# A change to a kernel

A Trainium2 kernel in Tile for eight cores. Each change is traced through the code before it is run; then its result is given, and at the end why.

## The inputs

From the reference program:

~~~python
kernel_name = 'mk_seq_preln_d1_jaxref_r4_7b0c52'
~~~

The reference program's inputs, by name, type and shape, before any split over the cores:

~~~text
L0_attn_x: bfloat16 [2, 2048, 256]
L0_attn_Wq: bfloat16 [256, 256]
L0_attn_Wk: bfloat16 [256, 256]
L0_attn_Wv: bfloat16 [256, 256]
L0_attn_Wb: bfloat16 [256, 4]
L0_attn_conv_q: bfloat16 [256, 1, 4]
L0_attn_conv_k: bfloat16 [256, 1, 4]
L0_attn_conv_v: bfloat16 [256, 1, 4]
L0_attn_g: bfloat16 [64]
L0_attn_Wo: bfloat16 [256, 256]
L0_ffn_centroids: bfloat16 [8, 256]
L0_ffn_routing_bias: bfloat16 [8]
L0_ffn_Wfc_r: bfloat16 [8, 1024, 256]
L0_ffn_Wproj_r: bfloat16 [8, 256, 1024]
L0_ffn_Wfc_sh: bfloat16 [2, 1024, 256]
L0_ffn_Wproj_sh: bfloat16 [2, 256, 1024]
~~~

## The kernel

This version passes the check below. Parts that the changes do not touch are left out, as marked.

~~~python
import numpy as np
import ml_dtypes
import concourse.bass as bass
from concourse import mybir
from concourse.libnrt import PhysicalAddress
from concourse.replica_groups import get_dma_mask_from_physical, logical_to_physical_core_id
AF = mybir.ActivationFunctionType
ALU = mybir.AluOpType
AX = mybir.AxisListType
BF = mybir.dt.bfloat16
F32 = mybir.dt.float32
GROUPS = [list(range(8))]
def input_shard_spec():
    c8 = ("core_a", "core_b", "hbm")
    return {
        "L0_attn_x": ("core_a", ("core_b", "hbm"), None),
        "L0_ffn_Wfc_r": (c8, None, None),
        "L0_ffn_Wproj_r": (c8, None, None),
        "L0_ffn_Wfc_sh": ("core_a", ("core_b", "hbm"), None),
        "L0_ffn_Wproj_sh": ("core_a", None, ("core_b", "hbm")),
    }
def _consts():
    i = np.arange(128)
    I, J = i[:, None], i[None, :]
# ... lines 25 to 40 left out
    c["iota1"] = np.tile(np.arange(1, 65), (128, 1))
    c["iota65"] = np.tile(np.arange(65, 129), (128, 1))
    c["io8"] = np.tile(np.arange(8), (128, 4))
    c["seg"] = np.tile((np.arange(32) % 4 != 0).astype(float)[None, :], (128, 1))
# ... lines 45 to 47 left out
    c["pini"] = np.tile(np.repeat([1.0, 0.0], 16)[None, :], (128, 1))
# ... lines 49 to 73 left out
def kernel(tc, ins, outs):
# ... lines 75 to 82 left out
    ):
        _n = [0]
        TAGS = {"ksq": "s1", "Ysb": "s1", "xn": "s2", "Pk": "s2", "diag": "s3", "lr0": "s3", "qkvT": "s4", "lr1": "s4"}
        KEEP = ("x", "pc", "cst", "idt", "xf", "xfb", "xfT", "cent", "rb", "mv2", "rs2", "cT", "s_pj", "ob", "acc", "g_sh", "g_fc0", "g_fc1", "g_pj0", "g_pj1")
        at_cm = tc.sbuf_pool(name="at", bufs=1)
        at = at_cm.__enter__()
        def T(shape, dt=BF, name="t"):
            _n[0] += 1
            return (sb if name in KEEP else at).tile(shape, dt, name=f"{name}_{_n[0]}", tag=TAGS.get(name, f"{name}_{_n[0]}"))
        def P(shape, dt=F32):
            _n[0] += 1
            return pp.tile(shape, dt, name=f"ps_{_n[0]}", tag="b")
        def H(shape, dt=F32):
            _n[0] += 1
            return pp.tile(shape, dt, name=f"ph_{_n[0]}", tag="b")
        E = mybir.EngineType
# ... lines 99 to 110 left out
        cw_b = T([128, 3, 2, 4], BF, "cwb")
        wqkv = T([128, 3, 2, 256], BF, "wqkv")
        pc = T([128, 72], F32, "pc")
        wb = T([128, 2, 4], BF, "wb")
# ... lines 115 to 123 left out
        def ld_cw(i, q):
            q.dma_start(out=cw_b[:, i], in_=ins["L0_attn_conv_" + "qkv"[i]][:, :, :].rearrange("(k p) o j -> p k (o j)", p=128))
        def ld_w(i, q):
            q.dma_start(out=wqkv[:, i], in_=ins["L0_attn_W" + "qkv"[i]][:, :].rearrange("(k p) c -> p k c", p=128))
        nc.scalar.preload_act_table_set("abs_reciprocal_sqrt_and_small")
        nc.sync.dma_start(out=x_sb[:, 3], in_=x[384:512, :])
        nc.scalar.dma_start(out=x_sb[:, 0:3], in_=x[0:384, :].rearrange("(t p) d -> p t d", p=128))
        nc.sync.dma_start(out=idt[:], in_=cdram[:, 0:128])
        ld_w(1, nc.scalar)
        ld_cw(1, nc.sync)
        ld_cw(2, nc.sync)
        ld_w(2, nc.sync)
        ld_cw(0, nc.sync)
        ld_w(0, nc.sync)
        nc.sync.dma_start(out=wb[:], in_=ins["L0_attn_Wb"][:, :].rearrange("(k p) c -> p k c", p=128))
        pid = nc.sync.partition_id()
        nc.sync.dma_start(out=pc[:], in_=pdram[:, :][bass.ds(pid * 128, 128), :])
        def late_loads():
            nc.sync.dma_start(out=fs_n[:], in_=ins["L0_ffn_Wfc_sh"][0].rearrange("(t p) d -> p t d", p=128))
            nc.sync.dma_start(out=ps_n[:], in_=ins["L0_ffn_Wproj_sh"][0].rearrange("(t p) f -> p t f", p=128))
            nc.sync.dma_start(out=fr_n[:], in_=ins["L0_ffn_Wfc_r"][0].rearrange("(t p) d -> p t d", p=128))
            nc.sync.dma_start(out=cst[:, 128:], in_=cdram[:, 128:])
            for h in range(2):
                nc.sync.dma_start(out=g_b[64 * h:64 * h + 64, :], in_=ins["L0_attn_g"][:].unsqueeze(1))
            nc.sync.dma_start(out=wo_b[:], in_=ins["L0_attn_Wo"][:, :].rearrange("(k p) c -> p k c", p=128))
            nc.sync.dma_start(out=cent[:], in_=ins["L0_ffn_centroids"][:, :])
            nc.sync.dma_start(out=rb_b[:], in_=ins["L0_ffn_routing_bias"][:].partition_broadcast(128))
            nc.sync.dma_start(out=pr_n[:], in_=ins["L0_ffn_Wproj_r"][0].rearrange("(t p) f -> p t f", p=128))
        def C(k):
            o, w = coff[k]
            return cst[:, o:o + w]
        ident = idt[:]
        def warm(n, cols=512, wps=None):
            wps = P([128, 512]) if wps is None else wps
            for i in range(n):
                nc.tensor.matmul(wps[:, 0:cols], wsrc[:, 0:128], wsrc[:, 0:cols], start=True, stop=True)
        warm(9)
        def cp(eng, out, in_):
            if eng is nc.scalar:
                eng.copy(out, in_)
            else:
                eng.tensor_copy(out, in_)
        I32 = mybir.dt.int32
        def rsqrt_ops(out, xin, n, iters=2):
            y, g, r = (T([128, n], F32, "nr_" + c)[:] for c in "ygr")
            V = nc.vector
            ops = [lambda: V.tensor_scalar(y.bitcast(I32), xin.bitcast(I32), -0.5, 0x5F3759DF, ALU.mult, ALU.add),
                   lambda: V.tensor_tensor(g, xin, y, ALU.mult)]
            for it in range(iters):
                o = out if it == iters - 1 else y
                ops.append(lambda: V.scalar_tensor_tensor(r, g, -0.5, y, ALU.mult, ALU.mult))
                if it < iters - 1:
                    ops.append(lambda: V.scalar_tensor_tensor(g, r, 1.5, g, ALU.add, ALU.mult))
                ops.append(lambda o=o: V.scalar_tensor_tensor(o, r, 1.5, y, ALU.add, ALU.mult))
            return iter(ops)
        diag = T([128, 3, 2, 4, 128], BF, "diag")
        def diag_pool(i, ct):
            n = len(ct)
            nc.gpsimd.tensor_tensor(diag[:, i, ct[0]:ct[-1] + 1].rearrange("p a b c -> p (a b) c"),
                                    ident.unsqueeze(1).to_broadcast([128, 4 * n, 128]),
                                    cw_b[:, i, ct[0]:ct[-1] + 1].rearrange("p a b -> p (a b)").unsqueeze(2).to_broadcast([128, 4 * n, 128]),
                                    ALU.mult)
        st = T([128, 4, 6], F32, "st")
        rs = T([128, 4], F32, "rs")
        xn = T([128, 4, 256], BF, "xn")
        xnT = T([128, 2, 516], BF, "xnT")
        hal = T([128, 8, 256], BF, "hal")
        hsel = T([128, 8, 3], BF, "hsel")
        pts = [H([128, 2, 128], BF) for t in range(4)]
        def xnT_t(t, eng):
            for k in range(2):
                nc.tensor.transpose(pts[t][:, k], xn[:, t, k * 128:k * 128 + 128], ident)
            cp(eng, xnT[:, :, 4 + 128 * t:132 + 128 * t], pts[t][:])
        def ln1(t):
            nc.vector.tensor_scalar(xn[:, t], x_sb[:, t], mv[:, t, 0:1], rs[:, t:t + 1], ALU.subtract, ALU.mult)
        def rstd(sl):
            nc.scalar.activation(rs[:, sl], mv[:, sl, 1], AF.Abs_reciprocal_sqrt, bias=eps[:, 0:1])
        nc.vector.bn_stats(st[:, 3], x_sb[:, 3])
        nc.vector.bn_aggr(mv[:, 3], st[:, 3])
        rstd(slice(3, 4))
        nc.vector.bn_stats(st[:, 2], x_sb[:, 2])
        ln1(3)
        nc.vector.bn_aggr(mv[:, 2], st[:, 2])
        rstd(slice(2, 3))
        nc.vector.bn_stats(st[:, 0], x_sb[:, 0])
        nc.vector.bn_stats(st[:, 1], x_sb[:, 1])
        ln1(2)
        nc.vector.bn_aggr(mv[:, 0], st[:, 0])
        nc.vector.bn_aggr(mv[:, 1], st[:, 1])
        xnT_t(3, nc.scalar)
        rstd(slice(0, 2))
        tc.keep_in_program_order(nc.scalar.preload_act_table_set("silu_and_others"))
        xnT_t(2, nc.vector)
        ln1(0)
        ln1(1)
        with tc.collective(replica_groups=GROUPS, shared_outs=[hal[:]], sems=1) as cc:
            (recv,) = cc.sems
            cc.remote_dma_broadcast_einops(hal[96:128], xn[96:128, 3], remote_sem=recv, repeat="R p f -> S p R f")
            cc.wait_inc(recv, 16, acquire=[hal[:]])
        nc.gpsimd.memset(fs_n[0:1, 0, 0:2], 0.0)
        late_loads()
        diag_pool(1, (0,))
        diag_pool(1, (1,))
        diag_pool(2, (0, 1))
        nc.gpsimd.tensor_copy(hsel[:].rearrange("p r j -> p (r j)"), pc[:, 48:72])
        diag_pool(0, (0, 1))
        s_sh = T([128, 2, 2, 256], BF, "s_sh")
        s_fc = T([128, 2, 1024], BF, "s_fc")
        s_pj = T([128, 8, 256], BF, "s_pj")
        def w_sh(eng):
            pt = P([128, 2, 256], BF)
            for k in range(2):
                for f in range(2):
                    nc.tensor.transpose(pt[:, k, f * 128:f * 128 + 128], fs_n[:, f, k * 128:k * 128 + 128], ident)
            cp(eng, s_sh[:, 0], pt[:])
            pt = P([128, 2, 256], BF)
            for f in range(2):
                for k in range(2):
                    nc.tensor.transpose(pt[:, f, k * 128:k * 128 + 128], ps_n[:, k, f * 128:f * 128 + 128], ident)
            cp(eng, s_sh[:, 1], pt[:])
        def w_fc(k, eng, hs_=range(2)):
            for h in hs_:
                pt = P([128, 4, 128], BF)
                for f in range(4):
                    nc.tensor.transpose(pt[:, f], fr_n[:, 4 * h + f, k * 128:k * 128 + 128], ident)
                cp(eng, s_fc[:, k, h * 512:h * 512 + 512], pt[:].rearrange("p f c -> p (f c)"))
        def w_pj(h, eng):
            pt = P([128, 2, 256], BF)
            for f in range(2):
                for k in range(2):
                    nc.tensor.transpose(pt[:, f, k * 128:k * 128 + 128], pr_n[:, k, (2 * h + f) * 128:(2 * h + f) * 128 + 128], ident)
            cp(eng, s_pj[:, 2 * h:2 * h + 2], pt[:])
        g_sh = T([128, 8, 1024], BF, "g_sh")
        g_fc = [T([128, 8, 1024], BF, "g_fc%d" % k) for k in range(2)]
        g_pj = [T([128, 8, 1024], BF, "g_pj%d" % k) for k in range(2)]
        bc_list = [(g_sh, s_sh[:].rearrange("p a b c -> p (a b c)")),
                   (g_fc[0], s_fc[:, 0]), (g_fc[1], s_fc[:, 1]),
                   (g_pj[0], s_pj[:, 0:4].rearrange("p a b -> p (a b)")),
                   (g_pj[1], s_pj[:, 4:8].rearrange("p a b -> p (a b)"))]
        exd = T([128, 8, 4], F32, "exd")
        cc_cm = tc.collective(replica_groups=GROUPS, shared_outs=[g[:] for g, _ in bc_list] + [exd[:]], sems=6)
        def gather(i, dst, src):
            cc.remote_dma_broadcast_einops(dst[:], src, remote_sem=cc.sems[i], repeat="R p f -> S p R f")
            cc.wait_inc(cc.sems[i], 16, acquire=[dst[:]])
        qkvT = T([128, 3, 2, 516], BF, "qkvT")
        def qkv_mm(i):
            ps = [P([128, 512]) for ct in range(2)]
            for ct in range(2):
                for k in range(2):
                    nc.tensor.matmul(ps[ct][:], wqkv[:, i, k, ct * 128:ct * 128 + 128], xnT[:, k, 4:516],
                                     start=(k == 0), stop=(k == 1))
            return ps
        def qkv_cp(i, ps, ct, eng):
            cp(eng, qkvT[:, i, ct, 4:516], ps[ct][:])
        def qkv_half(i, h):
            ps = []
            for ct in range(2):
                ps.append(P([128, 256]))
                for k in range(2):
                    nc.tensor.matmul(ps[ct][:], wqkv[:, i, k, ct * 128:ct * 128 + 128], xnT[:, k, 4 + 256 * h:260 + 256 * h],
                                     start=(k == 0), stop=(k == 1))
            return ps
        def qkv_half_cp(i, h, ps, ct, eng):
            cp(eng, qkvT[:, i, ct, 4 + 256 * h:260 + 256 * h], ps[ct][:])
        pk_ = qkv_half(1, 1)
        qkv_half_cp(1, 1, pk_, 0, nc.vector)
        qkv_half_cp(1, 1, pk_, 1, nc.vector)
        xnT_t(0, nc.vector)
        xnT_t(1, nc.vector)
        kt = T([128, 4, 256], BF, "kt")
        vt = T([128, 4, 256], BF, "vt")
        qT = T([128, 2, 512], BF, "qT")
        ksq = T([128, 4, 256], BF, "ksq")
        kss = T([128, 16], F32, "kss")
        rk = T([128, 16], F32, "rk")
        beta = T([128, 16], F32, "beta")
        c0, c1, s0, s1 = slice(0, 8), slice(8, 16), slice(0, 2), slice(2, 4)
        def h64(ap):
            return ap.rearrange("p t (h d) -> p (t h) d", h=4)
        def bc(ap, n):
            return ap.unsqueeze(2).to_broadcast([128, n, 64])
        def conv_mm(pk, i, t, cts=range(2)):
            for ct in cts:
                for j in range(4):
                    nc.tensor.matmul(pk[:, ct * 128:ct * 128 + 128],
                                     qkvT[:, i, ct, t * 128 + j + 1:t * 128 + j + 129], diag[:, i, ct, j],
                                     start=(j == 0), stop=(j == 3))
        def conv_k(t):
            pk = P([128, 256])
            conv_mm(pk[:], 1, t)
            nc.scalar.activation(kt[:, t], pk[:], AF.Silu)
        def conv_q(ct, pq, js):
            for j in js:
                nc.tensor.matmul(pq[:], diag[:, 0, ct, j], qkvT[:, 0, ct, j + 1:j + 513], start=(j == 0), stop=(j == 3))
        def silu_q(ct, pq):
            nc.scalar.activation(qT[:, ct], pq[:], AF.Silu)
        def k_sq(t):
            nc.vector.tensor_tensor(ksq[:, t], kt[:, t], kt[:, t], ALU.mult)
        def k_red(t):
            nc.vector.reduce_sum(kss[:, 4 * t:4 * t + 4], ksq[:, t].rearrange("p (h d) -> p h d", h=4), axis=AX.X)
        conv_k(3)
        pk_ = qkv_half(1, 0)
        k_sq(3)
        qkv_half_cp(1, 0, pk_, 0, nc.vector)
        qkv_half_cp(1, 0, pk_, 1, nc.scalar)
        k_red(3)
        conv_k(2)
        k_sq(2)
        k_red(2)
        pv_ = qkv_mm(2)
        qkv_cp(2, pv_, 0, nc.scalar)
        r1 = rsqrt_ops(rk[:, c1], kss[:, c1], 8)
        r0 = rsqrt_ops(rk[:, c0], kss[:, c0], 8)
        def run(it, n):
            for i in range(n):
                next(it)()
        conv_k(1)
        run(r1, 3)
        ph = H([128, 2, 4])
        for k in range(2):
            for r in range(8):
                nc.tensor.matmul(ph[:, k, 0:3], hal[96:128, r, k * 128:k * 128 + 128], hsel[96:128, r], start=(r == 0), stop=(r == 7))
        nc.vector.tensor_copy(xnT[:, :, 1:4], ph[:, :, 0:3])
        run(r1, 1)
        k_sq(1)
        run(r1, 1)
        k_red(1)
        run(r1, 2)
        pb = H([128, 4, 4])
        for t in range(4):
            for k in range(2):
                nc.tensor.matmul(pb[:, t], xnT[:, k, 4 + t * 128:4 + t * 128 + 128], wb[:, k], start=(k == 0), stop=(k == 1))
        nc.scalar.activation(beta[:], pb[:].rearrange("p t h -> p (t h)"), AF.Tanh, scale=0.5)
        ph = H([128, 6, 4])
        for i2 in range(3):
            for ct in range(2):
                for k in range(2):
                    nc.tensor.matmul(ph[:, 2 * i2 + ct, 0:3], wqkv[:, i2, k, ct * 128:ct * 128 + 128], xnT[:, k, 1:4],
                                     start=(k == 0), stop=(k == 1))
        nc.scalar.copy(qkvT[:].rearrange("p i c f -> p (i c) f")[:, :, 1:4], ph[:, :, 0:3])
        conv_k(0)
        qkv_cp(2, pv_, 1, nc.scalar)
        pq_ = qkv_mm(0)
        qkv_cp(0, pq_, 0, nc.scalar)
        w_sh(nc.scalar)
        rkb = T([128, 16], F32, "rkb")
        nc.gpsimd.tensor_scalar(beta[:], beta[:], 0.5, 0.5, ALU.mult, ALU.add)
        kn = T([128, 4, 256], BF, "kn")
        kb = T([128, 4, 256], BF, "kb")
        vb = T([128, 4, 256], BF, "vb")
        knT = T([128, 2, 512], BF, "knT")
        kbT = T([128, 2, 512], BF, "kbT")
        def k_scale(eng, dst, t0, t1, r):
            eng.tensor_tensor(h64(dst[:, t0:t1]), h64(kt[:, t0:t1]), bc(r[:, 4 * t0:4 * t1], 4 * (t1 - t0)), ALU.mult)
        nc.vector.tensor_tensor(rkb[:, c1], rk[:, c1], beta[:, c1], ALU.mult)
        k_scale(nc.gpsimd, kb, 2, 4, rkb)
        k_scale(nc.vector, kn, 3, 4, rk)
        k_scale(nc.vector, kn, 2, 3, rk)
        k_sq(0)
        k_red(0)
        _, (seq0, seqi) = nc.values_load_multi_w_load_instructions(
            pc[0:1, 42:44].bitcast(I32), engines=[E.DVE], min_val=0, max_val=4,
            skip_runtime_bounds_check_because="constants of this kernel")
        run(r0, 3)
        run(r0, 4)
        nc.vector.tensor_tensor(rkb[:, c0], rk[:, c0], beta[:, c0], ALU.mult)
        k_scale(nc.vector, kn, 0, 2, rk)
        k_scale(nc.gpsimd, kb, 0, 1, rkb)
        k_scale(nc.vector, kb, 1, 2, rkb)
        cc = cc_cm.__enter__()
        gather(0, *bc_list[0])
        def H2():
            return H([128, 2, 128])
        def sq(name):
            return [T([128, 2, 128], BF, name + str(s)) for s in range(2)]
        L8, L8T, G, o8T, o16 = sq("L8"), sq("L8T"), sq("G"), sq("o8T"), sq("o16")
        AA = []
        M2 = lambda ap: ap.unsqueeze(1).to_broadcast([128, 2, 128])
        SO = (1, 0)
        pv1 = P([128, 2, 256])
        pq0 = P([128, 512])
        def k_tr(src, dst, s, eng):
            pt = H([128, 2, 2, 128], BF)
            for t2 in range(2):
                for ct in range(2):
                    nc.tensor.transpose(pt[:, ct, t2], src[:, 2 * s + t2, ct * 128:ct * 128 + 128], ident)
            cp(eng, dst[:, :, 256 * s:256 * s + 256], pt[:].rearrange("p c t k -> p c (t k)"))
        conv_mm(pv1[:, 1], 2, 3)
        conv_q(0, pq0, (0, 1, 2))
        k_tr(kn, knT, 1, nc.scalar)
        conv_q(0, pq0, (3,))
        conv_mm(pv1[:, 0], 2, 2, (0,))
        k_tr(kb, kbT, 1, nc.scalar)
        conv_mm(pv1[:, 0], 2, 2, (1,))
        k_tr(kn, knT, 0, nc.scalar)
        silu_q(0, pq0)
        k_tr(kb, kbT, 0, nc.vector)
        AA = {}
        for s in SO:
            pAT, pA = H2(), H2()
            for t2 in range(2):
                sl = slice(s * 256 + t2 * 128, s * 256 + t2 * 128 + 128)
                for ct in range(2):
                    nc.tensor.matmul(pAT[:, t2], knT[:, ct, sl], kbT[:, ct, sl], start=(ct == 0), stop=(ct == 1))
            for t2 in range(2):
                sl = slice(s * 256 + t2 * 128, s * 256 + t2 * 128 + 128)
                for ct in range(2):
                    nc.tensor.matmul(pA[:, t2], kbT[:, ct, sl], knT[:, ct, sl], start=(ct == 0), stop=(ct == 1))
            nc.vector.tensor_tensor(L8T[s][:], pAT[:], M2(C("nu8")), ALU.mult)
            nc.vector.tensor_tensor(L8[s][:], pA[:], M2(C("nl8")), ALU.mult)
            Ac, ATc = T([128, 2, 128], BF, "Ac%d" % s), T([128, 2, 128], BF, "ATc%d" % s)
            nc.scalar.copy(ATc[:], pAT[:])
            if s == SO[0]:
                nc.scalar.copy(Ac[:], pA[:])
            AA[s] = (ATc, Ac)
        for s in SO:
            nc.gpsimd.tensor_tensor(G[s][:], L8[s][:], M2(ident), ALU.add)
        for s in SO:
            nc.gpsimd.tensor_tensor(o8T[s][:], AA[s][0][:], M2(C("off8t")), ALU.mult)
        def mm(out, l, r, first=True):
            for t in range(2):
                nc.tensor.matmul(out[:, t], l[:, t], r[:, t], start=first, stop=first or t == 1)
        def stage(d1, t1, d2=None, t2=None, add1=None, add2=None, fill=None):
            ps = {}
            for s in SO:
                ps[s] = [H2(), H2() if d2 is not None else None]
                if add1 is not None:
                    nc.tensor.matmul(ps[s][0][:], ident, add1(s), start=True, stop=False)
            if fill is not None:
                fill()
            for s in SO:
                p1, p2 = ps[s]
                if d2 is not None:
                    mm(p2, *t2(s))
                    if add2 is None:
                        nc.vector.tensor_copy(d2[s][:], p2[:])
                    else:
                        nc.vector.tensor_tensor(d2[s][:], p2[:], add2(s), ALU.add)
                mm(p1, *t1(s), first=add1 is None)
                if d2 is None and s == SO[1]:
                    nc.vector.tensor_copy(d1[s][:], p1[:])
                else:
                    nc.scalar.copy(d1[s][:], p1[:])
        def spec(ap):
            return ap.rearrange("p k (n c) -> p k n c", c=64)[:, :, :, 0:2]
        cAB = T([128, 2, 2, 9], F32, "cAB")
        cA, cB = cAB[:, 0], cAB[:, 1]
        sS = T([128, 2, 5], F32, "sS")
        nc.gpsimd.memset(sS[:], 0.0)
        zer = T([128, 8], F32, "zer")
        nc.gpsimd.memset(zer[:], 0.0)
        nc.gpsimd.memset(cA[:, :, 0:1], 1.0)
        nc.gpsimd.memset(cB[:, :, 0:1], 0.0)
        qe = T([128, 2, 512], BF, "qe")
        rq = T([128, 2, 8, 2], F32, "rq")
        P2, P2T = sq("P2"), sq("P2T")
        stage(P2, lambda s: (L8T[s][:], L8[s][:]), P2T, lambda s: (L8[s][:], L8T[s][:]))
        nc.scalar.copy(AA[0][1][:], pA[:])
        for s in SO:
            nc.gpsimd.tensor_tensor(o16[s][:], AA[s][1][:], M2(C("off16")), ALU.mult)
        pv0 = P([128, 2, 256])
        Y, Q4T = sq("Y"), sq("Q4T")
        stage(Q4T, lambda s: (P2[s][:], P2T[s][:]), Y, lambda s: (P2T[s][:], G[s][:]), lambda s: M2(ident), lambda s: G[s][:],
              fill=lambda: conv_mm(pv0[:, 1], 2, 1, (0,)))
        qkv_cp(0, pq_, 1, nc.scalar)
        conv_mm(pv0[:, 1], 2, 1, (1,))
        w_fc(0, nc.vector, (0,))
        X, XT = sq("X8"), sq("X8T")
        stage(X, lambda s: (Q4T[s][:], Y[s][:]), XT, lambda s: (Y[s][:], Q4T[s][:]))
        nc.scalar.activation(vt[:, s1], pv1[:], AF.Silu)
        conv_mm(pv0[:, 0], 2, 0)
        Pm = sq("Pm")
        stage(Pm, lambda s: (o8T[s][:], X[s][:]))
        nc.scalar.activation(vt[:, s0], pv0[:], AF.Silu)
        w_fc(0, nc.vector, (1,))
        gather(1, *bc_list[1])
        nc.gpsimd.tensor_tensor(qe[:, 0], qT[:, 0], qT[:, 0], ALU.mult)
        for s, c8 in ((s1, c1), (s0, c0)):
            nc.gpsimd.tensor_tensor(h64(vb[:, s]), h64(vt[:, s]), bc(beta[:, c8], 8), ALU.mult)
        D, DT = sq("D"), sq("DT")
        stage(DT, lambda s: (Pm[s][:], XT[s][:]), D, lambda s: (XT[s][:], Pm[s][:]), lambda s: XT[s][:], lambda s: X[s][:])
        sp = T([128, 2, 8, 3], BF, "sp")
        wu = T([128, 2, 2, 8, 2], F32, "wu")
        nc.vector.scalar_tensor_tensor(sp[:, :, :, 2:3], spec(kbT[:])[:, :, :, 1:2], -3.0, spec(knT[:])[:, :, :, 0:1], ALU.mult, ALU.mult)
        nc.vector.tensor_copy(wu[:, 0], spec(kbT[:]))
        kns = T([128, 2, 8, 2], BF, "kns")
        nc.vector.tensor_tensor(kns[:], spec(knT[:]), pc[:, 40:42].unsqueeze(1).unsqueeze(1).to_broadcast([128, 2, 8, 2]), ALU.mult)
        pq1 = P([128, 512])
        conv_q(1, pq1, (0, 1))
        N, NT = sq("N"), sq("NT")
        stage(N, lambda s: (DT[s][:], o16[s][:]), NT, lambda s: (o16[s][:], DT[s][:]))
        g32 = T([128, 1], F32, "g32")
        rb = T([128, 8], F32, "rb")
        wo = T([128, 2, 256], BF, "wo")
        Q2T, Y2 = sq("Q2T"), sq("Y2")
        stage(Q2T, lambda s: (N[s][:], NT[s][:]), Y2, lambda s: (NT[s][:], D[s][:]), lambda s: M2(ident), lambda s: D[s][:],
              fill=lambda: conv_q(1, pq1, (2,)))
        conv_q(1, pq1, (3,))
        silu_q(1, pq1)
        qs2 = T([128, 2, 8, 2], BF, "qs2")
        nc.gpsimd.tensor_tensor(qs2[:], spec(qT[:]), spec(qT[:]), ALU.mult)
        Xf = sq("Xf")
        Ysb = T([128, 4, 256], BF, "Ysb")
        Pk = T([128, 4, 256], BF, "Pk")
        Pv = T([128, 4, 256], BF, "Pv")
        pys = {}
        def py_pre(t):
            pys[t] = H([128, 256])
            nc.tensor.matmul(pys[t][:], C("idm2"), kn[:, t], start=True, stop=False)
        nc.vector.tensor_copy(g32[:], g_b[:])
        nc.vector.tensor_copy(rb[:], rb_b[:])
        nc.vector.tensor_scalar(wo[:], wo_b[:], g32[:, 0:1], None, ALU.mult)
        py_pre(2)
        py_pre(3)
        for s in SO:
            p1 = H2()
            mm(p1, Q2T[s][:], Y2[s][:])
            (nc.scalar.mul(Xf[s][:], p1[:], 3.0) if s == SO[0] else nc.vector.tensor_scalar(Xf[s][:], p1[:], 3.0, None, ALU.mult))
        py_pre(0)
        py_pre(1)
        for t in (2, 3, 0, 1):
            nc.tensor.matmul(pys[t][:], Xf[t // 2][:, t % 2], kn[:, t], start=False, stop=True)
        pco = H([128, 2, 2, 8])
        for t in (2, 3, 0, 1):
            nc.scalar.copy(Ysb[:, t], pys[t][:])
        def prod(eng, dst, b, t, c=slice(0, 256)):
            eng.tensor_tensor(dst[:, t, c], Ysb[:, t, c], b[:, t, c], ALU.mult)
        prod(nc.gpsimd, Pv, vb, 2)
        prod(nc.gpsimd, Pv, vb, 3, slice(128, 256))
        prod(nc.vector, Pk, kb, 2)
        prod(nc.vector, Pk, kb, 3)
        prod(nc.vector, Pv, vb, 3, slice(0, 128))
        prod(nc.vector, Pk, kb, 0)
        prod(nc.vector, Pv, vb, 0)
        prod(nc.vector, Pk, kb, 1)
        prod(nc.vector, Pv, vb, 1)
        tc.keep_in_program_order(nc.scalar.preload_act_table_set("abs_reciprocal_sqrt_and_small"))
        nc.tensor.matmul(pco[:].rearrange("p a c n -> p (a c n)"), C("ones")[0:1], C("pini")[0:1], start=True, stop=False)
        pqs = H([128, 2, 16])
        for ct in range(2):
            nc.tensor.matmul(pqs[:, ct].rearrange("p (n c) -> p n c", c=2), C("head"),
                             qs2[:, ct], start=True, stop=True)
        wpc = P([128, 512])
        warm(1, 256, wpc)
        pvs = H([128, 2, 16])
        for ct in range(2):
            for t in range(4):
                nc.tensor.matmul(pvs[:, ct, 4 * t:4 * t + 4], vb[:, t, ct * 128:ct * 128 + 128], C("sel4"), start=True, stop=True)
        nc.vector.tensor_copy(wu[:, 1], pvs[:].rearrange("p k (n c) -> p k n c", c=2))
        for n, (ab, t) in enumerate(((0, 2), (0, 3), (0, 0), (1, 0), (1, 2), (1, 3), (0, 1), (1, 1))):
            for ct in range(2):
                nc.tensor.matmul(pco[:, ab, ct, 2 * t:2 * t + 2], (Pv if ab else Pk)[:, t, ct * 128:ct * 128 + 128],
                                 C("chunk2" if ab else "nchunk2"), start=False, stop=(n == 7 and ct == 1))
            if n < 5:
                warm(1, 384 if n < 1 else 256, wpc)
        rqf = rq[:].rearrange("p k n c -> p (k n c)")
        nc.scalar.activation(rqf, pqs[:].rearrange("p k n -> p (k n)"), AF.Abs_reciprocal_sqrt, bias=z0[:, 0:1], scale=1.0)
        cb = T([128, 2, 8], F32, "cb")
        nc.vector.tensor_copy(cb[:], pco[:, 1])
        for ct in range(2):
            nc.vector.tensor_tensor_scan(cA[:, ct, 1:9], pco[:, 0, ct], zer[:], 1.0, ALU.mult, ALU.add)
        for ct in range(2):
# ... lines 586 to 590 left out
        gather(2, *bc_list[2])
        warm(2, 512, wpc)
        qn = T([128, 2, 8, 2], F32, "qn")
        nc.vector.tensor_tensor(qn[:], spec(qT[:]), rq[:], ALU.mult)
        nc.vector.tensor_tensor(sp[:, :, :, 0:2], qn[:], kns[:], ALU.mult)
        pal = H([128, 24])
        for ct in range(2):
# ... lines 598 to 606 left out
        for k in range(2):
            nc.tensor.transpose(pc8[:, k], cent[:, k * 128:k * 128 + 128], ident[0:8, 0:8])
        nc.scalar.copy(cT[:], pc8[:])
        pss = [P([128, 2, 128]) for t in range(4)]
        for t in range(4):
# ... lines 612 to 619 left out
        for ct in range(2):
# ... lines 621 to 623 left out
        for ct in range(2):
# ... lines 625 to 634 left out
        def nbias(sl):
            nc.vector.scalar_tensor_tensor(nb2[:, sl], mv2[:, sl, 0], -1.0, rs2[:, sl], ALU.mult, ALU.mult)
        def xfb_act(t):
            nc.scalar.activation(xfb[:, t], x2p[t][:], AF.Identity, bias=nb2[:, t:t + 1], scale=rs2[:, t:t + 1])
        def o_raw(t, eng):
            eng.tensor_tensor(ou[t][:].rearrange("p k (n c) -> p k n c", c=64),
                              qT[:, :, 128 * t:128 * t + 128].rearrange("p k (n c) -> p k n c", c=64),
                              Sd[:, :, 2 * t:2 * t + 2].unsqueeze(3).to_broadcast([128, 2, 2, 64]), ALU.mult)
        def o_add(t):
            so = ou[t][:].rearrange("p k (n c) -> p k n c", c=64)[:, :, :, 0:2]
            nc.vector.tensor_tensor(so, so, adds[:, :, 2 * t:2 * t + 2], ALU.add)
        def o_sq(t):
            nc.vector.tensor_tensor(osq[t][:], ou[t][:], ou[t][:], ALU.mult)
        def o_h(t):
            nc.vector.tensor_tensor(oh[t][:], ou[t][:], lb[t][:], ALU.mult)
        def o_norm(t):
            nc.tensor.matmul(pss[t][:], C("head"), osq[t][:], start=False, stop=True)
            nc.scalar.activation(lb[t][:], pss[t][:], AF.Abs_reciprocal_sqrt, bias=z0[:, 0:1], scale=1.0 / 64)
        def x2_res(t):
            x2p.append(P([128, 256]))
            nc.tensor.matmul(x2p[t][:], ident, x_sb[:, t], start=True, stop=False)
        def x2_wo(t):
            for ct in range(2):
                nc.tensor.matmul(x2p[t][:], oh[t][:, ct], wo[:, ct], start=False, stop=(ct == 1))
        def ln2_bn(t):
            nc.vector.bn_stats(st2[:, t], x2p[t][:])
        def ln2_aggr(h):
            for t in (2 * h, 2 * h + 1):
                nc.vector.bn_aggr(mv2[:, t], st2[:, t])
            h2 = slice(2 * h, 2 * h + 2)
            nc.scalar.activation(rs2[:, h2], mv2[:, h2, 1], AF.Abs_reciprocal_sqrt, bias=eps[:, 0:1])
# ... lines 666 to 671 left out
        x2_res(1)
        warm(1)
        o_add(0)
        o_add(1)
# ... lines 676 to 695 left out
        x2_wo(3)
        warm(6)
        ln2_bn(1)
        ln2_bn(2)
# ... lines 700 to 702 left out
        def xfb_dve(t):
            nc.vector.tensor_scalar(xfb[:, t], x2p[t][:], mv2[:, t, 0:1], rs2[:, t:t + 1], ALU.subtract, ALU.mult)
        def xfT_h(h, eng, pt):
            for t2 in range(2):
                for k in range(2):
                    nc.tensor.transpose(pt[:, k, 128 * t2:128 * t2 + 128], xfb[:, 2 * h + t2, k * 128:k * 128 + 128], ident)
            cp(eng, xfT[:, :, 256 * h:256 * h + 256], pt[:])
# ... lines 710 to 715 left out
        xfT_h(0, nc.vector, pts[0])
        warm(2)
        tc.keep_in_program_order(nc.scalar.preload_act_table_set("gelu_and_others"))
        xfb_dve(2)
# ... lines 720 to 723 left out
        def W(shape, dt=BF, name="w", tag=None):
            _n[0] += 1
            return wk.tile(shape, dt, name=f"{name}_{_n[0]}", tag=tag or f"{name}_{_n[0]}")
        def fc_w(e, k, f):
            if e < 8:
                return g_fc[k][:, e, f * 128:f * 128 + 128]
            r = (e - 8) * 4 + f // 2
            return g_sh[:, r, k * 256 + (f % 2) * 128:k * 256 + (f % 2) * 128 + 128]
        def pj_w(e, f):
            if e < 8:
                return g_pj[f // 4][:, e, (f % 4) * 256:(f % 4) * 256 + 256]
            r = (e - 8) * 4 + f // 2
            return g_sh[:, r, 512 + (f % 2) * 256:512 + (f % 2) * 256 + 256]
        io8 = C("io8").rearrange("p (t e) -> p t e", t=4)
        hs = [W([128, 8, 512], BF, "hs%d" % i) for i in range(2)]
        def fc1_sh(i, fs=range(8)):
            for f in fs:
                p1 = P([128, 512])
                for k in range(2):
                    nc.tensor.matmul(p1[:], fc_w(8 + i, k, f), xfT[:, k], start=(k == 0), stop=(k == 1))
                nc.scalar.activation(hs[i][:, f], p1[:], AF.Gelu)
        yb = []
        def ya(t):
            return yb[t // 2][:, t % 2]
        def fc1_half(i, h, fs):
            c = slice(256 * h, 256 * h + 256)
            for f in fs:
                p1 = P([128, 2, 256])
                for j in range(2):
                    for k in range(2):
                        nc.tensor.matmul(p1[:, j], fc_w(8 + i, k, f + j), xfT[:, k, c], start=(k == 0), stop=(k == 1))
                nc.scalar.activation(hs[i][:, f:f + 2, c], p1[:], AF.Gelu)
        def fc2_sh(i, ts, start=False, stop=False, fs=range(8)):
            for t in ts:
                for f in fs:
                    nc.tensor.matmul(ya(t), hs[i][:, f, t * 128:t * 128 + 128], pj_w(8 + i, f),
                                     start=(start and t == 0 and f == 0), stop=(stop and f == 7))
        V = nc.vector
# ... lines 762 to 764 left out
        def acc_t(t):
            V.tensor_tensor(acc[:, t], x2p[t][:], xf[:, t], ALU.add)
        def xlT_tr(hf):
            pt = H([128, 2, 256], BF)
            for t2 in range(2):
                for k in range(2):
                    nc.tensor.transpose(pt[:, k, 128 * t2:128 * t2 + 128], xfl[:, 2 * hf + t2, k * 128:k * 128 + 128], ident)
            V.tensor_copy(xlT[:, :, 256 * hf:256 * hf + 256], pt[:])
# ... lines 773 to 847 left out
        SW = [W([128, 8, 64], BF, "SW%d" % t) for t in range(4)]
        def onehot(t, io, e0=0, e1=8, eng=V):
            eng.tensor_tensor(S1[t][:, e0:e1], io.unsqueeze(1).to_broadcast([128, e1 - e0, 64]),
                            rank[:, t, e0:e1].unsqueeze(2).to_broadcast([128, e1 - e0, 64]), ALU.is_equal)
# ... lines 852 to 857 left out
        def weigh(eng, t, e0=0, e1=8):
            eng.tensor_tensor(SW[t][:, e0:e1], S1[t][:, e0:e1], wt[:, t, e0:e1].unsqueeze(2).to_broadcast([128, e1 - e0, 64]), ALU.mult)
        why = "the loaded tile is clamped when it is written"
        _, ns = nc.values_load_multi_w_load_instructions(tot[0:1, 0:8], engines=[E.PE, E.Activation, E.DVE], min_val=1, max_val=256,
                                                         skip_runtime_bounds_check_because=why)
# ... lines 863 to 867 left out
        RP = [nc.tensor.shape_register(i) for i in range(8)]
        RA = [nc.scalar.shape_register(i) for i in range(8)]
        RV = [nc.vector.shape_register(i) for i in range(8)]
# ... lines 871 to 874 left out
        def win(ap, e, t, dyn):
            if t == 0 or not dyn:
                return ap[:, :, 64 * t:64 * t + 64]
            return ap[:, :, bass.ds((o0, o1)[e % 2][3 * (e // 2) + t - 1], 64)]
        xgs, hes, Ps, ys = {}, {}, {}, {}
        def shp(ap, R, e):
            return ap if R is None else ap.shape_from_register(R[e])
        def pr_gather(p, S, pg, dyn=True):
            for t in range(4):
                for k in range(2):
                    nc.tensor.matmul(pg[t // 2][:, t % 2, k], xfb[:, t, k * 128:k * 128 + 128], S[t][:, 2 * p:2 * p + 2],
                                     start=True, stop=True)
            xs = W([128, 2, 2, 2, 2, 64], BF, "xs", tag="xs%d" % (p % 2))
            for b_, eng in enumerate((nc.scalar, V)):
                cp(eng, xs[:, b_], pg[b_][:])
            for e in (2 * p, 2 * p + 1):
                xgs[e] = W([128, 2, 256], BF, "xg", tag="xg%d" % (e % 4))
                for t in range(4):
                    cp(V if e % 2 else (nc.gpsimd if p or not dyn else nc.scalar), win(xgs[e], e, t, dyn), xs[:, t // 2, t % 2, :, e % 2])
        def ex_fc1(e, p1s, dyn=True):
            hes[e] = W([128, 8, 256], BF, "he", tag="he%d" % (e % 2))
            R, A = (RP, RA) if dyn else (None, None)
            for f2 in range(4):
                p1 = p1s(f2)
                for f in range(2):
                    for k in range(2):
                        nc.tensor.matmul(shp(p1[:, f], R, e), fc_w(e, k, 2 * f2 + f),
                                         shp(xgs[e][:, k], R, e), start=(k == 0), stop=(k == 1))
                nc.scalar.activation(shp(hes[e][:, 2 * f2:2 * f2 + 2], A, e), shp(p1[:], A, e), AF.Gelu)
        def ex_fc2(e, p2, dyn=True):
            R = RP if dyn else None
            for k in range(2):
                for f in range(8):
                    nc.tensor.matmul(shp(p2[:, k], R, e), pj_w(e, f)[:, k * 128:k * 128 + 128],
                                     shp(hes[e][:, f], R, e), start=(f == 0), stop=(f == 7))
            A = RV if dyn else None
            V.tensor_copy(shp(ysb[e % 2][:], A, e), shp(p2[:], A, e))
            for t in range(4):
                (V if e % 2 else nc.gpsimd).tensor_copy(yT[(e // 2) % 2][:, :, t, e % 2], win(ysb[e % 2], e, t, dyn))
        def pr_P(p, S, pp_):
            for t in range(4):
                nc.tensor.transpose(pp_[:, t], S[t][:, 2 * p:2 * p + 2].rearrange("p e c -> p (e c)"), ident)
            Ps[p] = W([128, 4, 128], BF, "P", tag="P%d" % (p % 2))
            V.tensor_copy(Ps[p][:], pp_[:])
        def pr_ytr(p, py):
            ys[p] = W([128, 4, 256], BF, "y", tag="y%d" % (p % 2))
            for t in range(4):
                for k in range(2):
                    nc.tensor.transpose(py[t // 2][:, t % 2, k * 128:k * 128 + 128], yT[p % 2][:, k, t].rearrange("p e c -> p (e c)"), ident)
            for hf in range(2):
                cp(nc.scalar if hf == 0 else V, ys[p][:, 2 * hf:2 * hf + 2], py[hf][:])
        def pr_scatter(p, dst, starts=(2,), stops=(1, 3), ts=range(4)):
            for t in ts:
                nc.tensor.matmul(dst(t), Ps[p][:, t], ys[p][:, t], start=(p == 0 and t in starts), stop=(p == 3 and t in stops))
        def PG():
            return [P([128, 2, 2, 2, 64]) for k in range(2)]
        def PY():
            return [P([128, 2, 256], BF) for i in range(2)]
        def P1(f2):
            return P([128, 2, 256])
# ... lines 935 to 975 left out
        def fc2_tail(out, i, t, fs):
            for f in fs:
                nc.tensor.matmul(out[:], hs[i][:, f, t * 128:t * 128 + 128], pj_w(8 + i, f),
                                 start=(i == 0 and f == 0), stop=(i == 1 and f == 7))
# ... lines 980 to 1022 left out
                def phys(r):
                    return logical_to_physical_core_id(base + r, arm.node_id_4)
# ... lines 1025 to 1047 left out
~~~

## The check

Each version is built for the chip and then run in the instruction-level simulator with its race detector on. The run must end, and the outputs must be finite and agree with the reference within bounds. A version can fail by a data race, a semaphore race, a deadlock, NaN or inf, wrong values, a read of memory that it has not written, or a refusal by the build. The simulator fills memory that was never written with NaN and refuses most reads of bytes that still belong to an earlier tile. Tile gives a tile its slot at its first write; tiles of one tag take their slots in the order in which the code first writes them, while other ready work may be reordered; a deadlock over slots is found when the kernel is built. The race detector takes semaphore waits and drains, with what follows from them, as order. Queue order serves between TensorE's matmuls and transposes, except in the row-tile case below; on another engine it does not order a compute instruction's write after an earlier compute instruction's read, whatever the distance. It also counts as data races, when nothing orders them, two engines on one PSUM bank and 32-partition quadrant, reads included; two matmuls from different row tiles of one tiling mode into one bank and quadrant; and two Pool instructions in which different Q7 cores both read or both write the same 16 partitions, the cores being counted from each operand's start partition. A wait on an engine's compute instruction covers its earlier compute instructions. Most reads of SBUF or PSUM bytes last written under another tensor's name are refused, padding included.

## Change 1, to the kernel above

~~~diff
--- before.py
+++ after.py
@@ -321,31 +321,37 @@
             nc.vector.tensor_tensor(ksq[:, t], kt[:, t], kt[:, t], ALU.mult)
         def k_red(t):
             nc.vector.reduce_sum(kss[:, 4 * t:4 * t + 4], ksq[:, t].rearrange("p (h d) -> p h d", h=4), axis=AX.X)
-        conv_k(3)
-        pk_ = qkv_half(1, 0)
-        k_sq(3)
-        qkv_half_cp(1, 0, pk_, 0, nc.vector)
-        qkv_half_cp(1, 0, pk_, 1, nc.scalar)
-        k_red(3)
-        conv_k(2)
-        k_sq(2)
-        k_red(2)
-        pv_ = qkv_mm(2)
-        qkv_cp(2, pv_, 0, nc.scalar)
         r1 = rsqrt_ops(rk[:, c1], kss[:, c1], 8)
         r0 = rsqrt_ops(rk[:, c0], kss[:, c0], 8)
         def run(it, n):
             for i in range(n):
                 next(it)()
-        conv_k(1)
-        run(r1, 3)
+        conv_k(3)
+        pk_ = qkv_half(1, 0)
+        k_sq(3)
+        conv_k(2)
+        qkv_half_cp(1, 0, pk_, 0, nc.vector)
+        k_red(3)
+        qkv_half_cp(1, 0, pk_, 1, nc.vector)
+        k_sq(2)
         ph = H([128, 2, 4])
         for k in range(2):
             for r in range(8):
                 nc.tensor.matmul(ph[:, k, 0:3], hal[96:128, r, k * 128:k * 128 + 128], hsel[96:128, r], start=(r == 0), stop=(r == 7))
+        k_red(2)
         nc.vector.tensor_copy(xnT[:, :, 1:4], ph[:, :, 0:3])
-        run(r1, 1)
+        run(r1, 2)
+        conv_k(1)
+        ph = H([128, 6, 4])
+        for i2 in (1, 2, 0):
+            for ct in range(2):
+                for k in range(2):
+                    nc.tensor.matmul(ph[:, 2 * i2 + ct, 0:3], wqkv[:, i2, k, ct * 128:ct * 128 + 128], xnT[:, k, 1:4],
+                                     start=(k == 0), stop=(k == 1))
+        nc.vector.tensor_copy(qkvT[:].rearrange("p i c f -> p (i c) f")[:, :, 1:4], ph[:, :, 0:3])
+        run(r1, 2)
         k_sq(1)
+        conv_k(0)
         run(r1, 1)
         k_red(1)
         run(r1, 2)
@@ -354,14 +360,8 @@
             for k in range(2):
                 nc.tensor.matmul(pb[:, t], xnT[:, k, 4 + t * 128:4 + t * 128 + 128], wb[:, k], start=(k == 0), stop=(k == 1))
         nc.scalar.activation(beta[:], pb[:].rearrange("p t h -> p (t h)"), AF.Tanh, scale=0.5)
-        ph = H([128, 6, 4])
-        for i2 in range(3):
-            for ct in range(2):
-                for k in range(2):
-                    nc.tensor.matmul(ph[:, 2 * i2 + ct, 0:3], wqkv[:, i2, k, ct * 128:ct * 128 + 128], xnT[:, k, 1:4],
-                                     start=(k == 0), stop=(k == 1))
-        nc.scalar.copy(qkvT[:].rearrange("p i c f -> p (i c) f")[:, :, 1:4], ph[:, :, 0:3])
-        conv_k(0)
+        pv_ = qkv_mm(2)
+        qkv_cp(2, pv_, 0, nc.scalar)
         qkv_cp(2, pv_, 1, nc.scalar)
         pq_ = qkv_mm(0)
         qkv_cp(0, pq_, 0, nc.scalar)
@@ -377,10 +377,10 @@
             eng.tensor_tensor(h64(dst[:, t0:t1]), h64(kt[:, t0:t1]), bc(r[:, 4 * t0:4 * t1], 4 * (t1 - t0)), ALU.mult)
         nc.vector.tensor_tensor(rkb[:, c1], rk[:, c1], beta[:, c1], ALU.mult)
         k_scale(nc.gpsimd, kb, 2, 4, rkb)
+        k_sq(0)
         k_scale(nc.vector, kn, 3, 4, rk)
+        k_red(0)
         k_scale(nc.vector, kn, 2, 3, rk)
-        k_sq(0)
-        k_red(0)
         _, (seq0, seqi) = nc.values_load_multi_w_load_instructions(
             pc[0:1, 42:44].bitcast(I32), engines=[E.DVE], min_val=0, max_val=4,
             skip_runtime_bounds_check_because="constants of this kernel")
~~~

### Trace

1. Hunks in order.
 - Hunk 1a: the `rsqrt_ops` set-up and `run` move above `conv_k(3)`. This touches the names `r1`, `r0` and the `nr_` tiles.
 - Hunk 1b: `conv_k(2)` moves above both `qkv_half_cp(1, 0, ...)` copies. The second copy goes from ScalarE to VectorE. This touches `qkvT[:, 1]`, `kt`, and PSUM tag "b".
 - Hunk 1c: the halo matmuls and the `xnT[:, :, 1:4]` copy move before `conv_k(1)`; the projected halo `ph` follows with i2 order (1, 2, 0) and a VectorE copy. `conv_k(0)` moves up.
 - Hunk 2: `qkv_mm(2)` and its first copy move below the Tanh; the old halo block and old `conv_k(0)` are removed.
 - Hunk 3: `k_sq(0)` and `k_red(0)` interleave with `k_scale`.

2. Hunk 1a: does the iterator still run all its operations? With iters=2 there are 2 first ops, then 3, then 2, which is 7. The old runs were 3+1+1+2 = 7 and the new ones are 2+2+1+2 = 7. Creating the lambdas early issues nothing. The first op reads `kss[:, c1]`, columns 8 to 15. `k_red(3)` writes 12:16 and `k_red(2)` writes 8:12, and both precede `run(r1, 2)`. The `nr_` tiles get slots only at first write, so early creation is harmless.

3. Hunk 1b: which `qkvT` columns exist when `conv_k(2)` is issued? Writers of `qkvT[:, 1]` by then are `qkv_half_cp(1, 1, pk_, 0, ...)` and its ct=1 twin. The slice `4 + 256 * h:260 + 256 * h` with h=1 is 260:516. No other writer is printed between `qkvT = T([128, 3, 2, 516], BF, "qkvT")` and this point, and that stretch is printed whole.

4. The reads by hand use `t * 128 + j + 1:t * 128 + j + 129`.
 - `conv_k(3)`: j=0 reads 385:513 and j=3 reads 388:516. Both lie inside 260:516.
 - `conv_k(2)`: j=0 reads 257:385, j=1 reads 258:386, j=2 reads 259:387, j=3 reads 260:388. Columns 257, 258 and 259 lie outside 260:516.
 Those three columns belong to half 0, whose slice is 4:260. In the new order the lines run `k_sq(3)`, `conv_k(2)`, `qkv_half_cp(1, 0, pk_, 0, nc.vector)`, and the ct=1 copy comes after `k_red(3)`.

5. Could the scheduler still place the half-0 copies first? Dependencies come from the traced order of accesses. A read traced before a write of the same bytes becomes a write-after-read edge, so the copies are held behind the convolution. The read cannot see the values. The old code traced both half-0 copies before `conv_k(2)`, giving a read-after-write edge; that edge is what the move removes.

6. Could earlier contents make the columns harmless? `qkvT` carries tag "s4", shared with `lr1`, which is not written in any printed line before this. Nothing printed memsets `qkvT`. So for both ct values the stationary operand at j=0, 1, 2 contains bytes this tile never had written. Its columns map to output partitions, so the first three rows of tile 2's keys become bad, and `nc.scalar.activation(kt[:, t], pk[:], AF.Silu)` would carry NaN into `kt[:, 2]`. The failure is the unwritten read itself.

7. Hunk 1c: `conv_k(1)` reads 129:260 at most, all in half 0, which is now written. `conv_k(0)` reads 1:132 and stands after the `[:, :, 1:4]` copy. The projected halo reads `xnT[:, k, 1:4]` after its VectorE write. Both new copies take PSUM on VectorE with one input into SBUF, which is legal. Each group of `ph` finishes before the next opens, so clearing bits in the bank loses no partial sum.

8. Hunk 2: `qkv_mm(2)` reads `xnT` 4:516, complete from the four `xnT_t` copies. Its output goes to 4:516, disjoint from 1:4, and its readers (`conv_mm(pv1[:, 1], 2, 3)` onward) come later. At the moved place only `pq_` stays live across later code, as before. The pool's `bufs` is in an omitted line, but nothing more long-lived is held.

9. Hunk 3: `k_sq(0)` reads `kt[:, 0]`, written by the earlier `conv_k(0)`; `k_red(0)` fills `kss[:, 0:4]` before `run(r0, 3)`. `k_scale` on tiles 2 and 3 uses `rk[:, c1]`, finished in step 2. No conflict arises here.

10. Weighing: the only fault found is step 4, and it is certain on every schedule, since the traced order fixes the read ahead of the write. It could also be noticed as NaN downstream, but the first thing met is a read of `qkvT` columns 257 to 259 that nothing has written. The forecast is a failure by an unwritten read.

Verdict before the run: it reads memory that it has not written, or goes out of bounds (chance of passing: 3 in 100).

### Result

The version read memory that it had not written, or went out of bounds.

~~~text
concourse.bass_interp.WorkerFailure: Worker process crashed during simulation: 1 (exit code 1), 3 (exit code 1), 4 (exit code 1), 6 (exit code 1), 7 (exit code 1), 8 (exit code 1)
Worker 1 raised RuntimeError: Attempt to read data for sbuf tensor qkvT_41_215 (id: 41) accessed memory that's partially uninitialized
(The other workers' errors are in this exception's `raised`, and on stderr.)
~~~

## Trying a fix

Step 4 found this fault: `qkvT_41_215` is `qkvT`, and its uninitialized part is columns 257 to 259, read by `conv_k(2)` before both half-0 copies. The repair must trace `conv_k(2)` after the copies for ct 0 and 1; both can stay on VectorE.

~~~diff
--- before.py
+++ after.py
@@ -330,8 +330,8 @@
         pk_ = qkv_half(1, 0)
         k_sq(3)
-        conv_k(2)
         qkv_half_cp(1, 0, pk_, 0, nc.vector)
         k_red(3)
         qkv_half_cp(1, 0, pk_, 1, nc.vector)
+        conv_k(2)
         k_sq(2)
         ph = H([128, 2, 4])
~~~

With both copies traced first, `conv_k(2)` reads 257:388 from columns 4:516, all written. `conv_k(1)` stays within 129:260, and `conv_k(0)` starts at column 1 after the halo copy. The two `pk_` tiles are released by copies that do not depend on `conv_k(2)`, so the PSUM demand matches the original order there. The remaining risk is a second fault in the moved halo block, whose early wait and slots touch lines left out; none is visible. Chance of passing: 88 in 100.

The patched version passed the check.

The pass confirms that tracing `conv_k(2)` after both half-0 copies cures the fault; the patched version was not run on a chip. Both copies stay on VectorE and the moved halo block stays. Given up is the placing of `conv_k(2)` ahead of the copies, which cannot stand with its columns. No other printed convolution needs mending. The hunks passed together, so none is proven alone.

## Why change 1 failed

Tile takes the dependency from the traced order: a write traced after a read of the same bytes is held behind that read, so the read never gets its values. The columns come from the code's slices, and the refusal from the check's rule on unwritten memory. Before the change, both half-0 copies were traced ahead of `conv_k(2)`, which protected its look-back across the half's edge.

A chip would be harmed too: by the code, the first three key rows of tile 2 would be computed from whatever bytes lay there (not run).

The trace in hindsight. Steps 3 to 6 decided it, and they hold: the half's edge, the look-back of the first three taps, and the traced order.

Step 7's bound, "`conv_k(1)` reads 129:260 at most", is right: at j=0 it reads 129:257 and at j=3 132:260, all inside half 0's 4:260. In step 2 the 7 operations and the runs 2+2+1+2 recount correctly.

Step 8 left the pool's `bufs` open, in a left-out line. The failing version was built, so its slots did not deadlock, but its simulation stopped at the read. The patched version ran to the end with the later moves in place, so the moved halo block, hunk 2 and hunk 3 passed together with the repair.

To carry over. When a convolution over a tile filled in halves is moved ahead of a half's copy, compute its first tap's column range, since the look-back can cross into the half not yet written.
